# A change to a kernel

A Trainium2 kernel in raw Bass. Each change is traced through the code before it is run; then its result is given, and at the end why.

## The inputs

From the reference program:

~~~python
kernel_name = 'mk_conv_seq_d2_conv_nchw512_6e242d'
~~~

The reference program's inputs, by name, type and shape:

~~~text
x: float32 [2, 512, 48, 48]
L0_conv_gn_w: float32 [512]
L0_conv_gn_b: float32 [512]
L0_conv_qkv_w: float32 [1536, 512]
L0_conv_qkv_b: float32 [1536]
L0_conv_proj_w: float32 [512, 512]
L0_conv_proj_b: float32 [512]
L1_conv_Wq: float32 [576, 512]
L1_conv_Wk: float32 [576, 512]
L1_conv_Wv: float32 [512, 512]
L1_conv_Wout: float32 [512, 512]
L1_conv_bout: float32 [512]
~~~

## The kernel

This version passes the check below. Parts that the changes do not touch are left out, as marked.

~~~python
from contextlib import ExitStack
import concourse.bass as bass
from concourse import mybir
F32 = mybir.dt.float32
F32R = mybir.dt.float32r
ALU = mybir.AluOpType
ACT = mybir.ActivationFunctionType
AX = mybir.AxisListType
P = 128
SIDE = 48
B, C, HW = 2, 512, SIDE * SIDE
T = B * HW
CT = C // P
D = 64
PAIRS = C // (2 * D)
GROUP = C // 32
CH = 384
NCH = T // CH
TT = CH // P
KT = HW // P
JB = HW // CH
KC = KT // 3
SLOTS = 2 * KC
NB = B * PAIRS * JB
# ... lines 25 to 42 stand in the diff
    return ctx.enter_context(nc.sbuf_tensor(name, shape, dt))
def norm_buffers(ctx, nc, psum, x_sb, par, gmat):
    N = B * CT
    gn = {"x": x_sb, "par": par, "gmat": gmat, "mean": psum[:, 6, 0:N], "pvar": psum[:, 7, 0:N],
          "stats": sb_(ctx, nc, "gn_stats", [P, N, JB, 6]), "mv": sb_(ctx, nc, "gn_mv", [P, N, 2])}
    for name in ("dif", "var", "sd", "rstd", "tmp", "scale", "shift"):
        gn[name] = sb_(ctx, nc, f"gn_{name}", [P, N])
    for name in ("parts_done", "tiles_done", "mean_mm", "dev_done", "var_mm", "var_done", "root_done", "step"):
        gn[name + "_sem"] = ctx.enter_context(nc.semaphore(name))
    gn["x_in"] = [ctx.enter_context(nc.semaphore(f"x_in{n}")) for n in range(N)]
    return gn
def norm_part(nc, dve, gn, n, j):
    b, c = divmod(n, CT)
    if j == 0:
        dve.wait_ge(gn["x_in"][n], 16)
    nc.vector.bn_stats(gn["stats"][:, n, j, :], gn["x"][:, c, b * HW + j * CH:b * HW + (j + 1) * CH])\
        .then_inc(gn["parts_done_sem"], 1)
def norm_tiles(nc, dve, gn, b):
    dve.wait_ge(gn["parts_done_sem"], CT * JB * (b + 1))
# ... lines 62 to 77 left out
def norm_scale(nc, dve, gn, b):
    s = slice(b * CT, (b + 1) * CT)
    dif, var, sd, rs, tmp = [gn[k][:, s] for k in ("dif", "var", "sd", "rstd", "tmp")]
    mean, pvar, scale, shift = [gn[k][:, s] for k in ("mean", "pvar", "scale", "shift")]
# ... lines 82 to 89 left out
    in_turn(nc.vector.tensor_tensor(dif, gn["mv"][:, s, 0], mean, ALU.subtract))
# ... lines 91 to 101 left out
    in_turn(nc.vector.tensor_tensor(scale, rs, gn["par"]["gn_w"], ALU.mult))
    in_turn(nc.vector.tensor_tensor(tmp, scale, mean, ALU.mult))
    in_turn(nc.vector.tensor_tensor(shift, gn["par"]["gn_b"], tmp, ALU.subtract))
    assert done[0] == (b + 1) * NORM_STEPS
def first_norm_stage(nc, gn, x_d, small, weights, w_in):
    with ExitStack() as ctx:
        small_in = ctx.enter_context(nc.semaphore("small_in"))
        block = ctx.enter_context(nc.Block())
        @block.sync
        def _(sp):
            def load_x(n):
                b, c = divmod(n, CT)
                sp.dma_start(gn["x"][:, c, b * HW:(b + 1) * HW],
                             x_d[c * P:(c + 1) * P, b * HW:(b + 1) * HW]).then_inc(gn["x_in"][n], 16)
            for n in range(CT):
                load_x(n)
                if n == 0:
                    for dst, src in small:
                        sp.dma_start(dst, src).then_inc(small_in, 16)
            for n, (dst, src) in enumerate(weights):
                sp.dma_start(dst, src).then_inc(w_in[n], 16)
# ... lines 123 to 133 left out
        def _(dve):
            for n in range(CT):
                for j in range(JB):
# ... lines 137 to 139 left out
def out_projection(nc, bank, w, att):
    for c in range(CT):
        mm = nc.tensor.matmul(bank, w[c], att[:, c, :], start=(c == 0), stop=(c == CT - 1))
    return mm
def qkv_stage(nc, name, psum, bufs, weights, w_in, qkv, norm=None, out_proj=None):
    with ExitStack() as ctx:
        def sem(n):
            return ctx.enter_context(nc.semaphore(f"{name}_{n}"))
        xc, att, res, hl, vo = bufs["xc"], bufs["att"], bufs["res"], bufs["hl"], bufs["vo"]
        emb, bias, bv = qkv["emb"], qkv["bias"], qkv["bv"]
        if out_proj:
            att_in = [out_proj["early"]["att_in"], sem("att_in1")]
            res_in = [out_proj["early"]["res_in"], sem("res_in1")]
        xc_ready = sem("xc_ready")
        out_mm = sem("out_mm")
        qk_mm = sem("qk_mm")
        v_mm = sem("v_mm")
        summed = sem("summed")
        high_done = sem("high_done")
        low_done = sem("low_done")
        v_done = sem("v_done")
        q_stored, k_stored = sem("q_stored"), sem("k_stored")
        v_stored = [sem(f"v_stored{p}") for p in range(2)]
        x_stored = [sem(f"x_stored{p}") for p in range(2)]
        emb_mm, emb_copied = sem("emb_mm"), sem("emb_copied")
        emb_dve, emb_pool = sem("emb_dve"), sem("emb_pool")
        block = ctx.enter_context(nc.Block())
        MT = 2 * CT
        def qk_bank(m):
            return psum[:, m % 4, 0:CH]
        def v_bank(p, tt):
            return psum[:, 4 + (TT * p + tt) % 2, 0:C]
        def out_bank(m):
            return psum[:, 6 + m % 2, 0:CH]
        def tokens(i):
            return bass.ds(i * CH, CH)
        def pairs_of_chunks(engine, pair):
            pair(0, False)
            with engine.Fori(1, NCH // 2 - 1) as it:
                pair(it, False)
            pair(NCH // 2 - 1, True)
        def add_embedding(engine, m):
            rows = bufs["emb_parts"][:, m, 0:SIDE].unsqueeze(2).broadcast_to([P, SIDE, SIDE])
            cols = bufs["emb_parts"][:, m, SIDE:2 * SIDE].unsqueeze(1).broadcast_to([P, SIDE, SIDE])
            return engine.tensor_tensor(bufs["emb_table"][:, m, :].rearrange("p (h w) -> p h w", h=SIDE),
                                        rows, cols, ALU.add)
        @block.sync
        def _(sp):
            def load_att(i, p):
                sp.dma_start(att[p][:, :, :], out_proj["att"].rearrange("(c p) t -> p c t", p=P)[:, :, tokens(i)])\
# ... lines 190 to 193 left out
            for dst, src, signal in weights:
                sp.dma_start(dst, src).then_inc(signal, 16)
# ... lines 196 to 198 left out
            def pair(it, last):
                for p in range(2):
                    i = 2 * it + p
                    if out_proj:
                        if not last:
                            sp.wait_ge(out_mm, CT * (i + 1))
                            load_att(i + 2, p)
                        sp.wait_ge(xc_ready, CT * (i + 1))
# ... lines 207 to 210 left out
                    for half, stored in ((0, q_stored), (1, k_stored)):
                        sp.wait_ge(low_done, MT * i + CT * (half + 1))
                        sp.dma_start(qkv["qk"].rearrange("m w p t -> p (m w) t")[:, half * MT:(half + 1) * MT, tokens(i)],
                                     hl[half].rearrange("p m w t -> p (m w) t")).then_inc(stored, 16)
                    sp.wait_ge(v_done, TT * (i + 1))
# ... lines 216 to 218 left out
            for p in range(2):
                if out_proj:
                    sp.wait_ge(x_stored[p], 16 * (NCH // 2))
                sp.wait_ge(v_stored[p], 16 * (NCH // 2))
            sp.wait_ge(q_stored, 16 * NCH)
            sp.wait_ge(k_stored, 16 * NCH)
        @block.tensor
        def _(pe):
# ... lines 227 to 235 left out
            if emb:
                pe.wait_ge(w_in[emb["w_at"]], 16)
                pe.wait_ge(w_in[emb["x_at"]], 16)
                for m in range(MT):
                    mm = nc.tensor.matmul(psum[:, 4 + m // 4, (m % 4) * P:(m % 4) * P + 2 * SIDE],
                                          emb["w"][:, m * P:(m + 1) * P], emb["x"][:, :], start=True, stop=True)
                mm.then_inc(emb_mm, 1)
# ... lines 243 to 246 left out
            def pair(it, last):
                for p in range(2):
                    i = 2 * it + p
                    pe.wait_ge(xc_ready, CT * (i + 1))
                    for m in range(MT):
# ... lines 252 to 255 left out
                        for c in range(CT):
                            mm = nc.tensor.matmul(qk_bank(m), qkv["w"][:, c, m * P:(m + 1) * P], xc[p][:, c, :],
                                                  start=(c == 0), stop=(c == CT - 1))
                        mm.then_inc(qk_mm, 1)
# ... lines 260 to 267 left out
                    for tt in range(TT):
# ... lines 269 to 272 left out
                        for c in range(CT):
                            mm = nc.tensor.matmul(v_bank(p, tt), xc[p][:, c, tt * P:(tt + 1) * P], qkv["wv"][:, c, :],
                                                  start=(c == 0), stop=(c == CT - 1))
                        mm.then_inc(v_mm, 1)
# ... lines 277 to 280 left out
        def _(act):
            if emb:
                act.wait_ge(emb_mm, 1)
                nc.scalar.activation(bufs["emb_parts"][:, :, :].rearrange("p (a m) t -> p a m t", a=2),
                                     psum[:, 4:6, :].rearrange("p a (m t) -> p a m t", m=4)[:, :, :, 0:2 * SIDE],
                                     ACT.Copy).then_inc(emb_copied, 1)
            def pair(it, last):
                for p in range(2):
# ... lines 289 to 301 left out
                    if norm and is_block(i, 1):
                        norm_root(nc, act, norm, 1)
# ... lines 304 to 311 left out
        def _(dve):
            def input_chunk(i, p):
                if out_proj:
                    dve.wait_ge(res_in[p], 16 * (i // 2 + 1))
                if not is_block(i, 0, 1):
# ... lines 317 to 319 left out
                for c in range(CT):
# ... lines 321 to 325 left out
                    else:
                        n = bass.ds(i // JB * CT + c, 1)
                        d = nc.vector.tensor_scalar(xc[p][:, c, :], norm["x"][:, c, tokens(i)], norm["scale"][:, n],
                                                    norm["shift"][:, n], ALU.mult, ALU.add)
# ... lines 330 to 338 left out
            def pair(it, last):
                for p in range(2):
                    i = 2 * it + p
                    for m in range(MT):
                        half, mt = divmod(m, CT)
                        high, low = hl[half][:, mt, 0, :], hl[half][:, mt, 1, :].bitcast(F32R)
                        if emb:
                            if is_block(i, 0):
                                dve.wait_ge((emb_dve, emb_pool)[m % 2], m // 2 + 1)
                            dve.wait_ge(qk_mm, MT * i + m + 1)
                            if not (is_block(i, 0) and m < 2):
                                dve.wait_ge(low_done, MT * i + m - 1)
                            nc.vector.tensor_tensor(bufs["sum"][m % 2][:, :], qk_bank(m),
                                                    emb_of(i, m), ALU.add).then_inc(summed, 1)
                            dve.wait_ge(high_done, MT * i + m + 1)
                            nc.vector.tensor_tensor(low, bufs["sum"][m % 2][:, :], high, ALU.subtract)\
                                .then_inc(low_done, 1)
                        else:
                            dve.wait_ge(high_done, MT * i + m + 1)
                            nc.vector.scalar_tensor_tensor(out=low, in0=qk_bank(m), scalar=bias[:, m:m + 1], in1=high,
                                                           op0=ALU.add, op1=ALU.subtract).then_inc(low_done, 1)
                        if norm and is_block(i, 1):
                            for k in range(m * CT * JB // MT, (m + 1) * CT * JB // MT):
                                norm_part(nc, dve, norm, CT + k // JB, k % JB)
                    if norm and is_block(i, 1):
                        norm_tiles(nc, dve, norm, 1)
                    if not (last and p == 1):
                        input_chunk(i + 1, 1 - p)
                    if norm and is_block(i, 1):
                        norm_scale(nc, dve, norm, 1)
                    for tt in range(TT):
                        if tt == 0 and not is_block(i, 0, 1):
                            dve.wait_ge(v_stored[p], 16 * it)
                        dve.wait_ge(v_mm, TT * i + tt + 1)
                        if bv is not None and is_block(i, 0):
# ... lines 374 to 379 left out
            def emb_of(i, m):
                return bufs["emb_table"][:, m, bass.ds(i % JB * CH, CH)]
            pairs_of_chunks(dve, pair)
def output_stage(nc, name, psum, bufs, early, bias, att_d, res_d, out_d):
    with ExitStack() as ctx:
        def sem(n):
            return ctx.enter_context(nc.semaphore(f"{name}_{n}"))
        xc, att, res = bufs["xc"], bufs["att"], bufs["res"]
        w, w_in = early["w"], early["w_in"]
        att_in = [early["att_in"], sem("att_in1")]
        res_in = [early["res_in"], sem("res_in1")]
        out_mm, summed = sem("out_mm"), sem("summed")
        stored = [sem(f"stored{p}") for p in range(2)]
        block = ctx.enter_context(nc.Block())
        def rows(d, i):
            return d.rearrange("(c p) t -> p c t", p=P)[:, :, bass.ds(i * CH, CH)]
        def bank(p, m):
            return psum[:, CT * p + m, 0:CH]
        @block.sync
        def _(sp):
            sp.dma_start(att[1][:, :, :], rows(att_d, 1)).then_inc(att_in[1], 16)
            sp.dma_start(res[1][:, :, :], rows(res_d, 1)).then_inc(res_in[1], 16)
            with sp.Fori(0, NCH // 2 - 1) as it:
                for p in range(2):
                    i = 2 * it + p
                    sp.wait_ge(out_mm, CT * (i + 1))
                    sp.dma_start(att[p][:, :, :], rows(att_d, i + 2)).then_inc(att_in[p], 16)
                    sp.wait_ge(summed, CT * (i + 1))
                    sp.dma_start(res[p][:, :, :], rows(res_d, i + 2)).then_inc(res_in[p], 16)
        @block.scalar
        def _(act):
            with act.Fori(0, NCH // 2) as it:
                for p in range(2):
                    act.wait_ge(summed, CT * (2 * it + p + 1))
                    act.dma_start(rows(out_d, 2 * it + p), xc[p][:, :, :]).then_inc(stored[p], 16)
# ... lines 415 to 417 left out
        def _(pe):
            pe.wait_ge(w_in, 16)
            def pair(it):
                for p in range(2):
                    i = 2 * it + p
                    pe.wait_ge(att_in[p], 16 * (it + 1))
                    if not is_block(i, 0, 1):
# ... lines 425 to 429 left out
            with pe.Fori(1, NCH // 2) as it:
                pair(it)
        @block.vector
        def _(dve):
            def pair(it):
                for p in range(2):
                    i = 2 * it + p
                    dve.wait_ge(res_in[p], 16 * (it + 1))
                    if not is_block(i, 0, 1):
                        dve.wait_ge(stored[p], 16 * it)
                    for m in range(CT):
                        dve.wait_ge(out_mm, CT * i + m + 1)
                        nc.vector.scalar_tensor_tensor(out=xc[p][:, m, :], in0=bank(p, m), scalar=bias[:, m:m + 1],
                                                       in1=res[p][:, m, :], op0=ALU.add, op1=ALU.add)\
                            .then_inc(summed, 1)
            pair(0)
            with dve.Fori(1, NCH // 2) as it:
                pair(it)
def attention_stage(nc, name, psum, bufs, qk_d, v_d, att_d, next_loads):
    with ExitStack() as ctx:
# ... lines 450 to 458 stand in the diff
        scored = sem("scored")
# ... lines 460 to 466 stand in the diff
        pv_done = sem("pv_done")
        den_copied, pv_copied = sem("den_copied"), sem("pv_copied")
        spread = sem("spread")
        spread_copied = sem("spread_copied")
        inverted = sem("inverted")
        normed = sem("normed")
# ... lines 473 to 506 stand in the diff
                            qk_d[bass.ds(hp, 1), :, :, bass.ds(b * HW + j * CH, CH)]
# ... lines 508 to 514 stand in the diff
                                    qk_d[bass.ds(PAIRS + hp, 1), w, :, bass.ds(b * HW + c * CH, CH)]
# ... lines 516 to 522 stand in the diff
                                .rearrange("(a p) d -> p a d", p=P)).then_inc(v_in[c], 16)
            for p in range(2):
                sp.wait_ge(stored[p], 16 * (NB // (2 * B)))
            for dst, src, signal in next_loads:
# ... lines 527 to 568 stand in the diff
                            mm = nc.tensor.matmul(psum[r:r + 32, 7, 0:CH], ones[:, :],
# ... lines 570 to 741 stand in the diff
    qk_d = dram("qk_scratch", (2 * CT, 2, P, T))
    v_d = dram("v_scratch", (T, C))
# ... lines 744 to 752 stand in the diff
            return w.rearrange("(c p) n -> p c n", p=P)
        def chunk_bufs(c2, stage, early, qkv):
            def two(name, shape):
                return [sb_(c2, nc, f"{name}{i}_{stage}", shape) for i in range(2)]
            def second(name):
                return sb_(c2, nc, f"{name}1_{stage}", [P, CT, CH])
            return {"xc": two("xc", [P, CT, CH]),
                    "att": [early["att"], second("attc")] if early else None,
                    "res": [early["res"], second("resc")] if early else None,
                    "hl": two("hl", [P, CT, 2, CH]) if qkv else None,
                    "vo": two("vo", [P, TT, C]) if qkv else None}
        def rows(d, i):
            return d.rearrange("(c p) t -> p c t", p=P)[:, :, i * CH:(i + 1) * CH]
        def early_loads(c1, stage, w, res_d):
            early = {"w": sb_(c1, nc, f"wo_{stage}", [P, CT, C]), "att": sb_(c1, nc, f"attc0_{stage}", [P, CT, CH]),
                     "res": sb_(c1, nc, f"resc0_{stage}", [P, CT, CH])}
            for signal in ("w_in", "att_in", "res_in"):
                early[signal] = c1.enter_context(nc.semaphore(f"{signal}_{stage}"))
            return early, [(early["w"][:, :, :], weights(w), early["w_in"]),
                           (early["att"][:, :, :], rows(att_d, 0), early["att_in"]),
                           (early["res"][:, :, :], rows(res_d, 0), early["res_in"])]
        def attention(layer, next_loads):
            with ExitStack() as c2:
                psum = c2.enter_context(nc.psum_tensor(f"psum_att{layer}", [P, 8, 512], F32))
                def two(name, shape, dt=F32):
# ... lines 778 to 788 stand in the diff
        with ExitStack() as c1:
            x_sb = sb_(c1, nc, "x_sb", [P, CT, T])
            wq = sb_(c1, nc, "wq0", [P, CT, 3 * C])
            bv = sb_(c1, nc, "bv0", [P, C])
            psum = c1.enter_context(nc.psum_tensor("psum_0", [P, 8, 512], F32))
            gn = norm_buffers(c1, nc, psum, x_sb, par, gmat)
            w = weights(qkv_w)
            w_in = semaphores(c1, "l0", 3)
            first_norm_stage(nc, gn, x, [(const_sb[:, :], consts), (par_sb[:, :], params)],
                             [(wq[:, :, 0:2 * C], w[:, :, 0:2 * C]), (wq[:, :, 2 * C:3 * C], w[:, :, 2 * C:3 * C]),
                              (bv[:, :], qkv_bv.partition_broadcast(P))], w_in)
            qkv_stage(nc, "l0", psum, chunk_bufs(c1, "l0", None, True), [], w_in,
                      {"w": wq[:, :, 0:2 * C], "w_at": 0, "wv": wq[:, :, 2 * C:3 * C], "wv_at": 1,
                       "bias": par["qkv_b"], "bv": bv, "bv_at": 2, "emb": None, "qk": qk_d, "v": v_d}, norm=gn)
        with ExitStack() as c1:
            early, loads = early_loads(c1, "l1", proj_w, x)
            we = sb_(c1, nc, "we1", [P, 2 * C])
            em = sb_(c1, nc, "em1", [P, 2 * SIDE])
            we_in, em_in, wq_in, wv_in = semaphores(c1, "l1", 4)
            attention(0, [(we[:, :], w1e, we_in), (em[:, :], emb, em_in)] + loads)
            wq = sb_(c1, nc, "wq1", [P, CT, 2 * C])
            wv = sb_(c1, nc, "wv1", [P, CT, C])
            bufs = chunk_bufs(c1, "l1", early, True)
            bufs["emb_parts"] = sb_(c1, nc, "emb_parts", [P, 2 * CT, 2 * SIDE])
            bufs["emb_table"] = sb_(c1, nc, "emb_table", [P, 2 * CT, HW])
            bufs["sum"] = [sb_(c1, nc, f"qk_sum{n}", [P, CH]) for n in range(2)]
            psum = c1.enter_context(nc.psum_tensor("psum_1", [P, 8, 512], F32))
            qkv_stage(nc, "l1", psum, bufs,
# ... lines 817 to 822 left out
        with ExitStack() as c1:
            early, loads = early_loads(c1, "l2", wout, h_d)
            attention(1, loads)
            psum = c1.enter_context(nc.psum_tensor("psum_2", [P, 8, 512], F32))
            output_stage(nc, "l2", psum, chunk_bufs(c1, "l2", early, False), early, par["bout"], att_d, h_d, out)
def position_embedding(np):
    f = np.float32
    n, side = 16, SIDE
    lx = np.log2(np.maximum(np.arange(side * n), 1).astype(f))
    lx[0] = -2.0
    lx = lx.reshape(side, n).T * np.arange(1, n + 1, dtype=f)[:, None]
    freq = np.stack([np.cos(lx), np.sin(lx)], 1).reshape(2 * n, side)
    xx = np.arange(0, n * side, dtype=f).reshape(side, n).T
    th = (np.arange(n, dtype=f) + f(0.5))[:, None] * xx / f(side * n) * f(6.283185307179586)
    time = np.stack([np.cos(th), np.sin(th)], 1).reshape(2 * n, side)
    e = np.zeros((P, 2 * side), f)
    e[0:2 * n, 0:side] = freq
    e[2 * n:4 * n, side:] = time
    return e
def constants(np):
    f = np.float32
    sel = np.zeros((P, P), f)
    for e in range(2):
# ... lines 846 to 852 stand in the diff
    import concourse.bacc as bacc
    from concourse.bass_utils import run_bass_kernel_spmd
    def cols(v):
        return np.asarray(v).reshape(-1, P).T
    qkv_w = np.asarray(L0_conv_qkv_w).reshape(8, D, 3, C).transpose(3, 2, 0, 1).reshape(C, 3 * C)
    qkv_b = np.asarray(L0_conv_qkv_b).reshape(8, D, 3).transpose(2, 0, 1).reshape(3 * C)
    wqk = np.concatenate([np.asarray(L1_conv_Wq), np.asarray(L1_conv_Wk)], 1)
    we = np.zeros((P, 2 * C), np.float32)
    we[0:D] = wqk[C:C + D]
    arrays = {
        "x": np.asarray(x).transpose(1, 0, 2, 3).reshape(C, T),
        "params": np.concatenate([cols(L0_conv_gn_w), cols(L0_conv_gn_b), cols(qkv_b[0:2 * C]),
                                  cols(L0_conv_proj_b), cols(L1_conv_bout)], 1),
        "qkv_w": qkv_w,
        "qkv_bv": qkv_b[2 * C:3 * C],
        "proj_w": np.asarray(L0_conv_proj_w).T,
        "w1": wqk[0:C], "w1v": np.asarray(L1_conv_Wv), "w1e": we,
        "wout": np.asarray(L1_conv_Wout),
        "emb": position_embedding(np),
        "consts": constants(np),
    }
    nc = bacc.Bacc("TRN2", target_bir_lowering=False, num_devices=1)
    arrays = {f"in_{k}": np.ascontiguousarray(v) for k, v in arrays.items()}
# ... lines 876 to 879 left out
    y = np.asarray(r.results[0]["out_y"])
    return np.ascontiguousarray(y.reshape(C, B, 48, 48).transpose(1, 0, 2, 3))
~~~

## The check

Each version is built for the chip and then run in the instruction-level simulator with its race detector on. The run must end, and the outputs must be finite and agree with the reference within bounds. A version can fail by a data race, a semaphore race, a deadlock, NaN or inf, wrong values, a read of memory that it has not written, or a refusal by the build. The simulator fills memory that was never written with NaN and refuses most reads of bytes that still belong to an earlier tile.

## Change 1, to the kernel above

~~~diff
--- before.py
+++ after.py
@@ -25,18 +25,18 @@
 SCALE = float(D) ** -0.5
 GN_EPS = 1e-5
 NORM_STEPS = 10
-SHIFT_DVE = 208
-EXP_LAG = 8
-PV_LAG = SLOTS + 5
-PV_COUNTS = [2, 2, 2, 2, 1, 2, 1, 1, 2, 1, 1, 1]
-PV_TILES = [list(range(sum(PV_COUNTS[:v]), sum(PV_COUNTS[:v + 1]))) for v in range(SLOTS)]
-SCORES_FIRST = ()
-DEN_AT = SLOTS - KT // 2
-SPREAD_AT = 1
-LAST_USE = [max(max(v for v in range(SLOTS) if set(PV_TILES[v]) & {3 * c, 3 * c + 1, 3 * c + 2}),
-                DEN_AT + (3 * c + 2) // 2) for c in range(KC)]
-INVERT_AT = [0, 1, 2, 4, 5, 6]
+SHIFT_DVE = 128
+SHIFT_LAG = 15
+EXP_LAG = 16
+PV_LAG = 18
+PV_TILES = [[0, 1], [2], [3, 4], [5], [6, 7], [8], [9, 10], [11], [12, 13], [14], [15, 16, 17], []]
+DEN_PAIRS = [[], [0], [], [1, 2], [], [3], [], [4, 5], [], [6], [], [7, 8]]
+PV_END = 10
+FREE_AT = [3, 3, 7, 7, 11, 11]
+REDUCE_AT, BROADCAST_AT, SPREAD_AT = 0, 2, 8
+INVERT_AT = [9, 12, 12, 13, 13, 14]
 PARTS = len(INVERT_AT)
+NORM_AT, STORE_AT = 3, 4
 def is_block(t, *numbers):
     return isinstance(t, int) and t in numbers
 def sb_(ctx, nc, name, shape, dt=F32):
@@ -450,9 +450,9 @@
         def sem(n):
             return ctx.enter_context(nc.semaphore(f"{name}_{n}"))
         kst, qst, vst, prob = bufs["kst"], bufs["qst"], bufs["vst"], bufs["prob"]
-        run, fold, mx = bufs["run"], bufs["fold"], bufs["mx"]
+        run, fold, mx, mcol = bufs["run"], bufs["fold"], bufs["mx"], bufs["mcol"]
         den, dsp, pvr, rec, ob = bufs["den"], bufs["dsp"], bufs["pvr"], bufs["rec"], bufs["ob"]
-        ones, sel = bufs["ones"], bufs["sel"]
+        ones, sel, ident = bufs["ones"], bufs["sel"], bufs["ident"]
         q_in = [sem(f"q_in{p}") for p in range(2)]
         k_in = [sem(f"k_in{c}") for c in range(KC)]
         v_in = [sem(f"v_in{c}") for c in range(KC)]
@@ -460,7 +460,9 @@
         copied = sem("copied")
         maxed = sem("maxed")
         folded = sem("folded")
-        reducing = sem("reducing")
+        turned = sem("turned")
+        reduced = sem("reduced")
+        broadcast = sem("broadcast")
         mx_ready = sem("mx_ready")
         dve_shifted, pool_shifted = sem("dve_shifted"), sem("pool_shifted")
         exp_done = sem("exp_done")
@@ -473,34 +475,52 @@
         stored = [sem(f"stored{p}") for p in range(2)]
         block = ctx.enter_context(nc.Block())
         def scored_count(g):
-            return SLOTS + g + 1
+            return 2 * SLOTS + g + 1
         def pv_count(t, v):
             return 2 * SLOTS + SLOTS * t + v + 1
-        def shifted_count(g):
-            return SLOTS + g + 1
         def maxed_count(t, s):
-            return (SLOTS - 2) * t + s - s // KC
-        def normed_count(t):
-            return t + 2
-        def s_bank(g):
-            return psum[:, 3 * (g % 2):3 * (g % 2) + 3, 0:CH]
+            return (SLOTS - 2) * t + s - 1
+        def unit(t, e):
+            return 2 * t + e + 1
+        def before(t, n):
+            return isinstance(t, int) and t < n
+        def live(t):
+            return not isinstance(t, int) or 0 <= t < NB
+        def s_bank(s):
+            return psum[:, 3 * (s % 2):3 * (s % 2) + 3, 0:CH]
+        def spare(s):
+            return psum[:, 3 * (s % 2):3 * (s % 2) + 3, CH:512]
+        def spare_bank(s, r):
+            return psum[:, 3 * (s % 2) + r, CH:512]
         pv_bank = psum[:, 6, 0:CH]
         den_bank = psum[:, 7, 0:CH]
         def chunk_of(par, s):
-            e, c = divmod(s, KC)
+            c, e = divmod(s, 2)
             return prob[par][:, e, 3 * c:3 * c + 3, :]
-        def parity(par, s):
-            return (par + s // SLOTS) % 2, s % SLOTS
-        def shift_part(engine, x, e, q0, q1):
-            return engine.tensor_tensor(x[:, :, q0:q1], x[:, :, q0:q1],
-                                        mx[e][:, q0:q1].unsqueeze(1).broadcast_to([P, 3, q1 - q0]), ALU.subtract)
+        def three(x):
+            return x.rearrange("p (r q) -> p r q", r=3)
+        def behind(t, par, s, lag):
+            d = (lag - s + SLOTS - 1) // SLOTS
+            return t - d, (par + d) % 2, s - lag + d * SLOTS
+        def shift_part(engine, par, s, q0, q1):
+            x = chunk_of(par, s)
+            m = mx[par][s % 2][:, q0:q1].unsqueeze(1).broadcast_to([P, 3, q1 - q0])
+            return engine.tensor_tensor(x[:, :, q0:q1], x[:, :, q0:q1], m, ALU.subtract)
+        def blocks(engine, body):
+            for t in range(4):
+                body(t, t % 2)
+            with engine.Fori(0, (NB - 4) // 2) as it:
+                for p in range(2):
+                    body(2 * it + 4 + p, p)
+            for t in range(NB, NB + 3):
+                body(t, t % 2)
         @block.sync
         def _(sp):
             with sp.Fori(0, B) as b, sp.Fori(0, PAIRS) as hp:
                 pair = b * PAIRS + hp
                 for j in range(JB):
                     t = pair * JB + j
-                    sp.wait_ge(scored, scored_count(SLOTS * t - SLOTS - 1))
+                    sp.wait_ge(scored, scored_count(SLOTS * (t - 1) - 1))
                     for half in range(2):
                         sp.dma_start(
                             qst[j % 2][half * D:(half + 1) * D, :, :].bitcast(F32),
@@ -508,7 +528,7 @@
                             .rearrange("m w (e p) t -> p (m w e) t", e=2)).then_inc(q_in[j % 2], 16)
                     if j == 0:
                         for c in range(KC):
-                            sp.wait_ge(scored, scored_count(SLOTS * (t - 1) + KC + c))
+                            sp.wait_ge(scored, scored_count(SLOTS * (t - 1) + 2 * c + 1))
                             for w in range(2):
                                 sp.dma_start(
                                     kst[w * D:(w + 1) * D, :, c * CH:(c + 1) * CH].bitcast(F32),
@@ -516,7 +536,7 @@
                                     .rearrange("m (e p) t -> p (m e) t", e=2)).then_inc(k_in[c], 16)
                     if j == 1:
                         for c in range(KC):
-                            sp.wait_ge(pv_done, pv_count(t - 2, LAST_USE[c]))
+                            sp.wait_ge(pv_done, pv_count(t - 2, 2 * c + 1))
                             sp.dma_start(
                                 vst[:, 3 * c:3 * c + 3, :],
                                 v_d[bass.ds(b * HW + c * CH, CH), bass.ds(hp * P, P)]
@@ -527,42 +547,55 @@
                 sp.dma_start(dst, src).then_inc(signal, 16)
         @block.tensor
         def _(pe):
-            pe.sem_inc(scored, SLOTS)
+            pe.sem_inc(scored, 2 * SLOTS)
             pe.sem_inc(pv_done, 2 * SLOTS)
+            def bank_free(t, s):
+                if not before(t, 1) or s >= 2:
+                    pe.wait_ge(copied, SLOTS * t + s - 1 if live(t) else SLOTS * NB)
+                if not before(t, 1) and s in (BROADCAST_AT + 2, BROADCAST_AT + 3) and live(t - 1):
+                    pe.wait_ge(mx_ready, unit(t - 1, s - BROADCAST_AT - 2))
+                if not before(t, 2) and s == SPREAD_AT + 2 and live(t - 2):
+                    pe.wait_ge(spread_copied, t - 1)
+            def turn(t, s, e):
+                pe.wait_ge(folded, 2 * unit(t, e))
+                for r in range(3):
+                    mm = nc.tensor.transpose(spare_bank(s, r), fold[e][:, r * P:(r + 1) * P], ident)
+                mm.then_inc(turned, 1)
+            def broadcast_max(t, s, e):
+                pe.wait_ge(reduced, unit(t, e))
+                for r in range(3):
+                    mm = nc.tensor.transpose(spare_bank(s, r), mcol[e][:, r:r + 1].broadcast_to([P, P]), ident)
+                mm.then_inc(broadcast, 1)
+            def spread_den(t, s):
+                pe.wait_ge(den_copied, t + 1)
+                for r in range(3):
+                    mm = nc.tensor.matmul(spare_bank(s, r), sel, den[:, r * P:(r + 1) * P], start=True, stop=True)
+                mm.then_inc(spread, 1)
             def scores(t, par, s):
-                bp, bs = parity(par, s)
-                blk = t + s // SLOTS
-                g = SLOTS * t + s
-                e, c = divmod(bs, KC)
-                if bs == 0:
-                    pe.wait_ge(q_in[bp], 32 * (blk // 2 + 1))
+                c, e = divmod(s, 2)
+                if s == 0:
+                    pe.wait_ge(q_in[par], 32 * (t // 2 + 1))
                 if e == 0:
-                    pe.wait_ge(k_in[c], 32 * (blk // JB + 1))
-                if not (is_block(t, 0) and s < 2):
-                    pe.wait_ge(copied, g - 1)
+                    pe.wait_ge(k_in[c], 32 * (t // JB + 1))
                 for k in range(3):
                     for w in range(2):
                         mm = nc.tensor.matmul(psum[:, 3 * (s % 2) + k, 0:CH],
                                               kst[:, e, (3 * c + k) * P:(3 * c + k + 1) * P],
-                                              qst[bp][:, 2 * w + e, :], start=(w == 0), stop=(w == 1))
+                                              qst[par][:, 2 * w + e, :], start=(w == 0), stop=(w == 1))
                 mm.then_inc(scored, 1)
-            def spread_den(t):
-                pe.wait_ge(den_copied, t + 1)
-                nc.tensor.matmul(den_bank, sel[:, :], den[:, :], start=True, stop=True).then_inc(spread, 1)
             def weigh(t, par, v):
-                if v == 0:
+                if v == 0 and not before(t, 1):
                     pe.wait_ge(pv_copied, t)
                 for kt in PV_TILES[v]:
                     if kt % 3 == 0:
                         pe.wait_ge(v_in[kt // 3], 16 * (t // JB + 1))
-                        pe.wait_ge(exp_done, SLOTS * t + KC + kt // 3 + 1)
+                        pe.wait_ge(exp_done, SLOTS * t + 2 * (kt // 3) + 2)
                     for e in range(2):
                         mm = nc.tensor.matmul(psum[e * D:(e + 1) * D, 6, 0:CH], vst[:, kt, e * D:(e + 1) * D],
                                               prob[par][:, e, kt, :], start=(kt == 0), stop=(kt == KT - 1))
-                if v >= DEN_AT:
-                    j = v - DEN_AT
-                    if j == 0:
-                        pe.wait_ge(spread_copied, t)
+                for j in DEN_PAIRS[v]:
+                    if j == 0 and not before(t, 1):
+                        pe.wait_ge(den_copied, t)
                     for e in range(2):
                         for odd in range(2):
                             r = 64 * e + 32 * odd
@@ -570,172 +603,160 @@
                                                   prob[par][:, e, 2 * j + odd, :], start=(j == 0),
                                                   stop=(j == KT // 2 - 1), tile_position=(0, r))
                 mm.then_inc(pv_done, 1)
-            def body(t, par, n_scores=SLOTS):
-                for v in range(SLOTS):
-                    if v < n_scores and v in SCORES_FIRST:
-                        scores(t, par, PV_LAG + v)
-                    if v == SPREAD_AT and not is_block(t, 0):
-                        spread_den(t - 1)
-                    weigh(t, par, v)
-                    if v < n_scores and v not in SCORES_FIRST:
-                        scores(t, par, PV_LAG + v)
-            for s in range(PV_LAG):
-                scores(0, 0, s)
-            body(0, 0)
-            with pe.Fori(0, (NB - 4) // 2) as it:
-                for p in range(2):
-                    body(2 * it + 1 + p, 1 - p)
-            for t in range(NB - 3, NB):
-                body(t, t % 2, n_scores=max(0, min(SLOTS, SLOTS * (NB - t) - PV_LAG)))
-            spread_den(NB - 1)
+            def body(t, par):
+                for s in range(SLOTS):
+                    bank_free(t, s)
+                    if not before(t, 1) and live(t - 1):
+                        if s in (REDUCE_AT, REDUCE_AT + 1):
+                            turn(t - 1, s, s - REDUCE_AT)
+                        if s in (BROADCAST_AT, BROADCAST_AT + 1):
+                            broadcast_max(t - 1, s, s - BROADCAST_AT)
+                    if not before(t, 2) and live(t - 2) and s == SPREAD_AT:
+                        spread_den(t - 2, s)
+                    if live(t):
+                        scores(t, par, s)
+                    tv, pv, v = behind(t, par, s, PV_LAG)
+                    if live(tv):
+                        weigh(tv, pv, v)
+            blocks(pe, body)
         @block.scalar
         def _(act):
             def copy(t, par, s):
-                bp, bs = parity(par, s)
-                blk = t + s // SLOTS
-                g = SLOTS * t + s
-                if bs % KC == 0:
-                    act.wait_ge(scored, scored_count(g))
+                c, e = divmod(s, 2)
+                if c == 0:
+                    act.wait_ge(scored, scored_count(SLOTS * t + s))
+                    if not before(t, 1):
+                        act.wait_ge(reduced, unit(t - 1, e))
                 else:
-                    act.wait_ge(maxed, maxed_count(blk, bs))
-                act.wait_ge(pv_done, pv_count(blk - 2, LAST_USE[bs % KC]))
-                nc.scalar.activation(chunk_of(bp, bs), s_bank(s), ACT.Copy).then_inc(copied, 1)
+                    act.wait_ge(maxed, maxed_count(t, s))
+                if not before(t, 2):
+                    act.wait_ge(pv_done, pv_count(t - 2, FREE_AT[c]))
+                nc.scalar.activation(chunk_of(par, s), s_bank(s), ACT.Copy).then_inc(copied, 1)
+            def copy_max(t, par, s, e):
+                act.wait_ge(broadcast, unit(t, e))
+                if not before(t, 2):
+                    act.wait_ge(dve_shifted, SLOTS * (t - 2) + SLOTS - 1 + e)
+                    act.wait_ge(pool_shifted, SLOTS * (t - 2) + SLOTS - 1 + e)
+                nc.scalar.activation(three(mx[par][e][:, :]), spare(s), ACT.Copy).then_inc(mx_ready, 1)
             def exponential(t, par, s):
-                act.wait_ge(dve_shifted, shifted_count(SLOTS * t + s))
-                act.wait_ge(pool_shifted, shifted_count(SLOTS * t + s))
+                act.wait_ge(dve_shifted, SLOTS * t + s + 1)
+                act.wait_ge(pool_shifted, SLOTS * t + s + 1)
                 x = chunk_of(par, s)
                 nc.scalar.activation(x, x, ACT.Exp, scale=SCALE).then_inc(exp_done, 1)
-            def evacuate(t, par):
+            def copy_weighted(t, par):
+                act.wait_ge(pv_done, pv_count(t, PV_END))
+                if not before(t, 2):
+                    act.wait_ge(normed, t - 1)
+                nc.scalar.activation(pvr[par][:, :], pv_bank, ACT.Copy).then_inc(pv_copied, 1)
+            def copy_den(t):
                 act.wait_ge(pv_done, pv_count(t, SLOTS - 1))
-                if not is_block(t, 0):
-                    act.wait_ge(normed, normed_count(t - 2))
-                nc.scalar.activation(pvr[par][:, :], pv_bank, ACT.Copy).then_inc(pv_copied, 1)
-                act.wait_ge(spread, t)
+                if not before(t, 1):
+                    act.wait_ge(spread, t)
                 nc.scalar.activation(den[:, :], den_bank, ACT.Copy).then_inc(den_copied, 1)
-            def copy_spread(t):
+            def copy_spread(t, s):
                 act.wait_ge(spread, t + 1)
-                act.wait_ge(inverted, PARTS * t)
-                nc.scalar.activation(dsp[:, :], den_bank, ACT.Copy).then_inc(spread_copied, 1)
+                if not before(t, 1):
+                    act.wait_ge(inverted, PARTS * t)
+                nc.scalar.activation(three(dsp[:, :]), spare(s), ACT.Copy).then_inc(spread_copied, 1)
             def store(t, par):
                 pair = t // JB
                 pair_row, j_off = (pair % PAIRS) * P, (pair // PAIRS) * HW + (t % JB) * CH
-                act.wait_ge(normed, normed_count(t))
+                act.wait_ge(normed, t + 1)
                 act.dma_start(att_d[bass.ds(pair_row, P), bass.ds(j_off, CH)], ob[par][:, :])\
                     .then_inc(stored[par], 16)
-            def body(t, par, n_copies=SLOTS):
-                for k in range(SLOTS):
-                    if k == PV_LAG - 2 - EXP_LAG and not is_block(t, 0):
-                        evacuate(t - 1, 1 - par)
-                    if k < n_copies:
-                        copy(t, par, EXP_LAG + k)
-                    if k == PV_LAG - EXP_LAG and not is_block(t, 0):
-                        copy_spread(t - 1)
-                    exponential(t, par, k)
-                if not is_block(t, 0, 1):
-                    store(t - 2, par)
-            for s in range(EXP_LAG):
-                copy(0, 0, s)
-            for t in range(2):
-                body(t, t)
-            with act.Fori(0, (NB - 4) // 2) as it:
-                for p in range(2):
-                    body(2 * it + 2 + p, p)
-            body(NB - 2, 0)
-            body(NB - 1, 1, n_copies=SLOTS - EXP_LAG)
-            store(NB - 2, 0)
-            evacuate(NB - 1, 1)
-            copy_spread(NB - 1)
-            store(NB - 1, 1)
+            def body(t, par):
+                for s in range(SLOTS):
+                    te, pe_, se = behind(t, par, s, EXP_LAG)
+                    if live(te):
+                        exponential(te, pe_, se)
+                    if s == 5 and not before(t, 2) and live(t - 2):
+                        copy_weighted(t - 2, par)
+                    if s == 6 and not before(t, 2) and live(t - 2):
+                        copy_den(t - 2)
+                    if live(t):
+                        copy(t, par, s)
+                    if s in (BROADCAST_AT, BROADCAST_AT + 1) and not before(t, 1) and live(t - 1):
+                        copy_max(t - 1, 1 - par, s, s - BROADCAST_AT)
+                    if s == SPREAD_AT and not before(t, 2) and live(t - 2):
+                        copy_spread(t - 2, s)
+                    if s == STORE_AT and not before(t, 3) and live(t - 3):
+                        store(t - 3, 1 - par)
+            blocks(act, body)
             for p in range(2):
                 act.wait_ge(stored[p], 16 * (NB // 2))
         @block.gpsimd
         def _(pool):
-            pool.sem_inc(pool_shifted, SLOTS)
             with pool.Fori(0, NB // 2) as it:
                 for par in range(2):
                     t = 2 * it + par
-                    for e in range(2):
-                        u = 2 * t + e
-                        pool.wait_ge(folded, 2 * (u + 1))
-                        pool.wait_ge(dve_shifted, shifted_count(KC * (u - 1) - 1))
-                        pool.wait_ge(pool_shifted, shifted_count(KC * (u - 1) - 1))
-                        pool.sem_inc(reducing, 1)
-                        nc.gpsimd.partition_all_reduce(mx[e][:, :], fold[e][:, :], P, bass.bass_isa.ReduceOp.max)\
-                            .then_inc(mx_ready, 1)
-                        for c in range(KC):
-                            pool.wait_ge(mx_ready, u + 1)
-                            pool.wait_ge(copied, SLOTS * t + KC * e + c + 1)
-                            shift_part(nc.gpsimd, chunk_of(par, KC * e + c), e, SHIFT_DVE, CH)\
-                                .then_inc(pool_shifted, 1)
+                    for s in range(SLOTS):
+                        if s < 2:
+                            pool.wait_ge(mx_ready, unit(t, s))
+                        pool.wait_ge(copied, SLOTS * t + s + 1)
+                        shift_part(nc.gpsimd, par, s, SHIFT_DVE, CH).then_inc(pool_shifted, 1)
         @block.vector
         def _(dve):
-            def maximum(t, par, s, first_units=False):
-                g = SLOTS * t + s
-                bp, bs = parity(par, s)
-                e, c = divmod(bs, KC)
-                u = 2 * t + s // KC
-                if c == 0:
-                    return
+            def reduce(t, s, e):
+                dve.wait_ge(turned, unit(t, e))
+                if live(t + 1):
+                    dve.wait_ge(scored, scored_count(SLOTS * (t + 1) + s))
+                if not before(t, 1):
+                    dve.wait_ge(broadcast, unit(t - 1, e))
+                nc.vector.tensor_reduce(mcol[e][:, :], spare(s), AX.X, ALU.max).then_inc(reduced, 1)
+            def maximum(t, par, s):
+                c, e = divmod(s, 2)
                 r = run[e]
-                dve.wait_ge(scored, scored_count(g))
-                before = maxed_count(t + s // SLOTS, bs) - 1
+                dve.wait_ge(scored, scored_count(SLOTS * t + s))
                 if c == 1:
-                    dve.wait_ge(copied, g)
-                    if not (first_units and s < SLOTS):
-                        dve.wait_ge(folded, 2 * (u - 1))
-                    other = chunk_of(bp, bs - 1)
+                    dve.wait_ge(copied, SLOTS * t + s - 1)
+                    if not before(t, 1):
+                        dve.wait_ge(folded, 2 * unit(t - 1, e))
+                    other = chunk_of(par, s - 2)
                 else:
-                    dve.wait_ge(maxed, before)
+                    dve.wait_ge(maxed, maxed_count(t, s - 2))
                     other = r[:, :, :]
                 nc.vector.tensor_tensor(r[:, :, :], s_bank(s), other, ALU.max).then_inc(maxed, 1)
                 if c == KC - 1:
-                    dve.wait_ge(maxed, before + 1)
-                    if not (first_units and s < SLOTS):
-                        dve.wait_ge(mx_ready, u - 1)
+                    dve.wait_ge(maxed, maxed_count(t, s))
+                    if not before(t, 1):
+                        dve.wait_ge(turned, unit(t - 1, e))
                     nc.vector.tensor_tensor(fold[e][:, :], r[:, 0, :], r[:, 1, :], ALU.max).then_inc(folded, 1)
-                    dve.wait_ge(folded, 2 * u + 1)
+                    dve.wait_ge(folded, 2 * unit(t, e) - 1)
                     nc.vector.tensor_tensor(fold[e][:, :], fold[e][:, :], r[:, 2, :], ALU.max).then_inc(folded, 1)
             def shift(t, par, s):
-                dve.wait_ge(mx_ready, 2 * t + s // KC + 1)
+                if s < 2:
+                    dve.wait_ge(mx_ready, unit(t, s))
                 dve.wait_ge(copied, SLOTS * t + s + 1)
-                shift_part(nc.vector, chunk_of(par, s), s // KC, 0, SHIFT_DVE).then_inc(dve_shifted, 1)
+                shift_part(nc.vector, par, s, 0, SHIFT_DVE).then_inc(dve_shifted, 1)
             def invert(t, part):
                 dve.wait_ge(spread_copied, t + 1)
-                dve.wait_ge(normed, normed_count(t - 1))
+                if not before(t, 1):
+                    dve.wait_ge(normed, t)
                 q = slice(part * CH // PARTS, (part + 1) * CH // PARTS)
                 nc.vector.reciprocal(rec[:, q], dsp[:, q]).then_inc(inverted, 1)
             def norm(t, par):
                 dve.wait_ge(inverted, PARTS * (t + 1))
                 dve.wait_ge(pv_copied, t + 1)
-                if not is_block(t, 0, 1):
+                if not before(t, 2):
                     dve.wait_ge(stored[par], 16 * (t // 2))
                 nc.vector.tensor_tensor(ob[par][:, :], pvr[par][:, :], rec[:, :], ALU.mult).then_inc(normed, 1)
-            def body(t, par, n_max=SLOTS):
-                for k in range(SLOTS):
-                    if k < n_max:
-                        maximum(t, par, EXP_LAG + k, first_units=is_block(t, 0))
-                    if not is_block(t, 0, 1):
-                        for part in range(PARTS):
-                            if INVERT_AT[part] == k:
-                                invert(t - 2, part)
-                        if k == INVERT_AT[-1] + 1:
-                            norm(t - 2, par)
-                    shift(t, par, k)
-            dve.sem_inc(dve_shifted, SLOTS)
-            dve.sem_inc(normed, 1)
-            for s in range(EXP_LAG):
-                maximum(0, 0, s, first_units=True)
-            for t in range(2):
-                body(t, t)
-            with dve.Fori(0, (NB - 4) // 2) as it:
-                for p in range(2):
-                    body(2 * it + 2 + p, p)
-            body(NB - 2, 0)
-            body(NB - 1, 1, n_max=SLOTS - EXP_LAG)
-            for t in (NB - 2, NB - 1):
-                for part in range(PARTS):
-                    invert(t, part)
-                norm(t, t % 2)
+            def body(t, par):
+                for s in range(SLOTS):
+                    if s in (REDUCE_AT, REDUCE_AT + 1) and not before(t, 1) and live(t - 1):
+                        reduce(t - 1, s, s - REDUCE_AT)
+                    if live(t) and s >= 2:
+                        maximum(t, par, s)
+                    ts, ps, ss = behind(t, par, s, SHIFT_LAG)
+                    if live(ts):
+                        shift(ts, ps, ss)
+                    for part in range(PARTS):
+                        if INVERT_AT[part] == s and not before(t, 2) and live(t - 2):
+                            invert(t - 2, part)
+                        if INVERT_AT[part] == s + SLOTS and not before(t, 3) and live(t - 3):
+                            invert(t - 3, part)
+                    if s == NORM_AT and not before(t, 3) and live(t - 3):
+                        norm(t - 3, 1 - par)
+            blocks(dve, body)
 def program(nc, x, params, qkv_w, qkv_bv, proj_w, w1, w1v, w1e, wout, emb, consts, out):
     def dram(name, shape, dt=F32):
         return nc.dram_tensor(name, shape, dt, kind="Internal").ap()
@@ -744,9 +765,10 @@
     att_d = dram("att_scratch", (C, T))
     h_d = dram("h_scratch", (C, T))
     with ExitStack() as ctx:
-        const_sb = sb_(ctx, nc, "const_sb", [P, 32 + P + P])
+        const_sb = sb_(ctx, nc, "const_sb", [P, 32 + 3 * P])
         par_sb = sb_(ctx, nc, "par_sb", [P, 2 * CT + 2 * CT + CT + CT])
         ones, sel, gmat = const_sb[:, 0:32], const_sb[:, 32:32 + P], const_sb[:, 32 + P:32 + 2 * P]
+        ident = const_sb[:, 32 + 2 * P:32 + 3 * P]
         par = {"gn_w": par_sb[:, 0:CT], "gn_b": par_sb[:, CT:2 * CT], "qkv_b": par_sb[:, 2 * CT:4 * CT],
                "proj_b": par_sb[:, 4 * CT:5 * CT], "bout": par_sb[:, 5 * CT:6 * CT]}
         def weights(w):
@@ -778,11 +800,12 @@
                     return [sb_(c2, nc, f"{name}{i}_{layer}", shape, dt) for i in range(2)]
                 bufs = {"kst": sb_(c2, nc, f"kst_{layer}", [P, 2, HW], F32R), "qst": two("qst", [P, 4, CH], F32R),
                         "vst": sb_(c2, nc, f"vst_{layer}", [P, KT, P]), "prob": two("prob", [P, 2, KT, CH]),
-                        "run": two("run", [P, 3, CH]), "fold": two("fold", [P, CH]), "mx": two("mx", [P, CH]),
+                        "run": two("run", [P, 3, CH]), "fold": two("fold", [P, CH]),
+                        "mx": [two(f"mx{p}", [P, CH]) for p in range(2)], "mcol": two("mcol", [P, 3]),
                         "den": sb_(c2, nc, f"den_{layer}", [P, CH]), "dsp": sb_(c2, nc, f"dsp_{layer}", [P, CH]),
                         "pvr": two("pvr", [P, CH]),
                         "rec": sb_(c2, nc, f"rec_{layer}", [P, CH]), "ob": two("ob", [P, CH]),
-                        "ones": ones, "sel": sel}
+                        "ones": ones, "sel": sel, "ident": ident}
                 attention_stage(nc, f"att{layer}", psum, bufs, qk_d, v_d, att_d, next_loads)
         def semaphores(c1, stage, n):
             return [c1.enter_context(nc.semaphore(f"w_in{i}_{stage}")) for i in range(n)]
@@ -846,7 +869,7 @@
         sel[64 * e, 64 * e:64 * e + 64] = 1
         sel[64 * e + 32, 64 * e:64 * e + 64] = 1
     g = np.kron(np.eye(P // GROUP, dtype=f), np.full((GROUP, GROUP), 1.0 / GROUP, f))
-    return np.ascontiguousarray(np.concatenate([np.ones((P, 32), f), sel, g], 1))
+    return np.ascontiguousarray(np.concatenate([np.ones((P, 32), f), sel, g, np.eye(P, dtype=f)], 1))
 def kernel(x, L0_conv_gn_w, L0_conv_gn_b, L0_conv_qkv_w, L0_conv_qkv_b, L0_conv_proj_w, L0_conv_proj_b,
            L1_conv_Wq, L1_conv_Wk, L1_conv_Wv, L1_conv_Wout, L1_conv_bout):
     import numpy as np
~~~

### Trace

1. The diff, in order.
- Constants: new lags (`SHIFT_LAG` 15, `EXP_LAG` 16, `PV_LAG` 18), `PV_TILES`, `DEN_PAIRS`, `FREE_AT`, slot numbers for reduce, broadcast, spread, invert, norm and store.
- Attention header: buffers `mcol`, `ident`; semaphores `turned`, `reduced`, `broadcast` replace `reducing`.
- Helpers: `scored` preload 24, slot order `c, e = divmod(s, 2)`, `spare` = columns 384:512 of the score banks, `behind`, `blocks`.
- SP: new waits before the q, k and v loads.
- PE: `bank_free`, `turn`, `broadcast_max` (transposes into `spare_bank`), `spread_den` into `spare_bank`.
- ACT: `copy_max`, `copy_weighted`, `copy_den`, `copy_spread` out of `spare`.
- Pool: `partition_all_reduce` removed, shifts only. DVE: `reduce` added.
- Program: `const_sb` grows by an identity; `mx` becomes four tiles.

Sizes: KT 18, KC 6, SLOTS 12, JB 6, NB 48, CH 384. Slot s uses banks 0-2 (even) or 3-5 (odd).

2. Operands. Transposes are fp32 [128,128] into PSUM columns 384:512, aligned words. `ident` comes in through `consts`, which `constants` widens to 32+384 columns. `mcol[e][:, r:r+1].broadcast_to([P, P])` is a zero-step transpose input. The Trainium skill does not say whether TensorE takes it, so a refusal stays open. Growth is two [P,384] fp32 tiles plus 512 B, about 3.6 KiB; the total is not summed here. Pool touches only SBUF. The transposes and `spread_den` precede `scores` in a slot, and the score group opens with `start=(w == 0)` and nothing between its two matmuls, so the written-bits hold.

3. Loops. `blocks` runs t = 0..3, then 4..47 (22 trips × 2, parity p = t%2), then 48..50. `behind` with lag 18 gives d=2, v=s+6 for s<6 and d=1, v=s−6 for s≥6. Lag 15 gives d=2, ss=s+9 for s<3, else d=1, ss=s−3. Lag 16 gives d=2 for s<4, else se=s−4. Every (t, v) is visited once. `weigh` at v=11 has empty `PV_TILES` but `DEN_PAIRS` [7,8], so `mm` is defined.

4. May PE write a bank group while readers of slot g−2 are busy? `bank_free` waits `copied ≥ 12t+s−1`, which is the copy of g−2. That copy waits `maxed_count(t, s)` = 10t+s−1 for s≥2; maxima come at s=2..11, so (0,2) is count 1 and the count is right. For s<2 the copy waits `reduced ≥ unit(t−1, e)`, which covers DVE's read of `spare`. At s=4,5 PE waits `mx_ready` for `copy_max` at s=2,3; at s=10, `spread_copied ≥ t−1`. `reduce` waits `scored` of the same slot, so it does not meet the score matmuls. `copy_max` and `copy_spread` follow `copy(t, s)` on ACT's strict FIFO, and that copy waited on `maxed`, so PE and DVE have left the banks. Closed for live t.

5. The same in the tail, t=48, where `scores` and `copy` are absent. PE s=0,1: `turn(47)` after `copied ≥ 576`. PE s=2: `broadcast_max` writes spare banks 0-2 after `reduced ≥ unit(47,0)`, which covers the reduce on those banks; s=3 does the same for banks 3-5. s=4,5 wait `mx_ready`. s=8: `spread_den(46)` writes banks 0-2 after that. t=49, s=8: `spread_den(47)` follows the wait at (48,10), `spread_copied ≥ 47`, which is `copy_spread(46)`. No overlap remains.

6. Small buffers. `fold[e]`: the rewrite waits `turned ≥ unit(t−1,e)`, and `turn` waits `folded ≥ 2·unit(t,e)` (2 for e=0, 4 for e=1). `mcol[e]`: `reduce` waits `broadcast ≥ unit(t−1,e)`. `mx[par][e]`: the rewrite waits shifted ≥ 12(t−2)+11+e, the last shift with that e (s=10+e). Shifts wait `mx_ready` at s<2 only, and later shifts on that engine inherit the wait. `run[e]`: c=1 waits `folded ≥ 2·unit(t−1,e)`. DVE's read `chunk_of(par, s−2)` waits `copied ≥ 12t+s−1`, and Pool's in-place shift of that chunk comes after `mx_ready`, which descends from `folded` and `maxed`. All have a line.

7. `prob[par]` overwritten by `copy(t, s)`: `FREE_AT[c]`. c=0 holds kt 0-2, read by PV at v=0,1 and by den pairs 0 (v=1) and 1 (v=3), so 3. c=1 (kt 3-5): PV v=2,3, pairs 1,2 at v=3, so 3. c=2 (6-8): pair 4 at v=7. c=3 (9-11): kt 11 at v=7, pair 5 at v=7. c=4,5: pairs 7,8 at v=11. Den reads need exp: pair 2 (kt 4,5) at v=3 follows the c=1 wait at v=2; pair 5 follows kt 9 at v=6; pair 8 follows kt 15 at v=10. The exp wait 12t+2c+2 covers both e. MATMULs complete in program order per the Trainium skill (TensorE: Matmul & The Clock Gate), so one `pv_done` count covers the earlier ones.

8. SP loads. q: `scored ≥ 24+12(t−1)`, real count 12(t−1), so all of block t−2. k: real count 12(t−1)+2c+2, slot 2c+1 of block t−1. v, issued at j=1: `pv_count(t−2, 2c+1)`, where t−2 is the last block of the previous pair. The last PV read of chunk c is kt 3c+2, at v=1,3,5,7,9 and 10 (≤11). At t=1 the largest value is 24−12+12 = 24, equal to the preload. Shared `q_in` and `k_in` waits take the full 32.

9. Banks 6 and 7. `copy_weighted` waits v=10, the last PV matmul; v=11 writes bank 7 only. `weigh(t, 0)` waits `pv_copied ≥ t`; pair 0 waits `den_copied ≥ t`. `den`: `copy_den(t)` waits `spread ≥ t`. `dsp`: waits `inverted ≥ 6t`. `rec`: `invert` waits `normed ≥ t`. Part 0 of t runs at (t+2, 9), the rest at (t+3, 0..2), `norm` at (t+3, 3), so counts stay in block order. `pvr[par]`: `normed ≥ t−1` is norm(t−2).

10. Deadlock, block T, each wait against its producer's slot.
- PE (T,0) `turn` needs DVE (T−1,10), which needs earlier scores and `turn` at PE (T−1,0). DVE `reduce` (T,0) needs PE `scores` (T,0), issued after `turn`.
- PE (T,2) needs `copy`(T,0), which needs `reduce`(T,0); ACT's exp(T−2,8) ahead of it needs the shift at DVE (T−1,11).
- PE `weigh`(T−2,6) at s=0 needs exp(T−2,7) at ACT (T−1,11); v=10 at s=4 needs exp(T−2,11) at ACT (T,3); `weigh`(T−1,0) at s=6 needs exp(T−1,1) and `copy_weighted` at ACT (T,5), which needs PE (T,4).
- ACT `copy`(T,s): `FREE_AT` 3 and 7 are PE (T−1,9) and (T,1); 11 is PE (T,5), needed from s=8.
- `copy_den` at (T,6) needs PE (T,5); PE (T,7) needs it. It precedes `copy`(T,6), needed by PE (T,8).
- ACT (T,4) exp(T−1,0) needs DVE `shift` at (T,3), which needs `copy_max` at (T,2). `store`(T−3) at (T,4) needs `norm` at DVE (T,3); DVE's `maximum`(T,3) needs `copy`(T,1).
- SP: k loads for t wait on block t−1 scores, which need nothing later from SP. v chunk 5 waits `weigh`(t−2,11) at PE (t,5), and PE needs chunk 0 at (t,6) and q of t+1 at (t+1,0), both later.
Every producer sits earlier in its stream than the consumer's dependents.

11. Values. `turn` puts queries r·128.. on partitions; the reduce over X gives the max per query into [P,3]; the broadcast transpose gives out[i,j] = mcol[j,r], which `three(mx)` lays at q = 128r+j. `dsp` is laid out the same way. The stage ends with ACT waiting `stored ≥ 16·24`.

12. Weighing. No unordered access, count error or cycle follows from the printed lines. The riskiest new access is the PE write into the spare columns of banks that DVE and ACT also read; it is closed by `bank_free` with its `copied`, `mx_ready` and `spread_copied` waits, and by `act.wait_ge(reduced, unit(t - 1, e))`. The open points are the zero-step transpose input and the unsummed SBUF total. The forecast is a pass.

Verdict before the run: it passes the check (chance of passing: 66 in 100).

### Result

The version passed the check. It also gave the right result on a Trainium2 chip.

## Why change 1 passed

A near version deadlocked:

~~~text
DeadlockException: Deadlock detected!
simulate(): machine quiescent with 5 timeline(s) still parked — deadlock:
  The program has branches, so an instruction said to be still to come may never run.
  Core 0: PE is stuck at I-2836 (EventSemaphore): att0_spread_copied (Sem174) is 48 and must be >= 49. Everything found on this core that adds to it has run; ACT I-3565 (Activation, kernel.py:660) is the last in program order.
[cut]
~~~

From that version to this one:

~~~diff
--- before.py
+++ after.py
@@ -555,5 +555,5 @@
                 if not before(t, 1) and s in (BROADCAST_AT + 2, BROADCAST_AT + 3) and live(t - 1):
                     pe.wait_ge(mx_ready, unit(t - 1, s - BROADCAST_AT - 2))
-                if not before(t, 2) and s == SPREAD_AT + 2:
+                if not before(t, 2) and s == SPREAD_AT + 2 and live(t - 2):
                     pe.wait_ge(spread_copied, t - 1)
             def turn(t, s, e):
~~~

The easiest place to break is the tail of `blocks`, `for t in range(NB, NB + 3)`, where t runs 48, 49, 50 and most producers have stopped. The rule comes from the code: a wait in the tail may ask only for a count that live blocks produce.

`copy_spread(t - 2, s)` runs only under `live(t - 2)`, so ACT adds to `spread_copied` once for each of blocks 0 to 47, 48 in all. In `bank_free`, `pe.wait_ge(spread_copied, t - 1)` at `s == SPREAD_AT + 2` asks for 47 at t=48, 48 at t=49 and 49 at t=50. The added `and live(t - 2)` drops the last one, since block 48 does not exist. The near version lacked it, and the message matches: PE stuck at I-2836, `att0_spread_copied` "is 48 and must be >= 49", with ACT I-3565 (Activation), likely the last `copy_spread`, already run.

The neighbouring waits are bounded the same way: `copied` is capped at `SLOTS * NB` = 576, and the `mx_ready` wait carries `live(t - 1)`. Dropping the wait at t=50 loses no ordering, because PE runs no `scores`, `weigh`, transpose or `spread_den` in that block. The waits at t=48 and t=49 stay; the first keeps `spread_den(47)` off banks 0-2 until `copy_spread(46)` has read them.

The trace in hindsight. One figure is off, without effect on the result: the SBUF growth in step 2 is 2 × 1536 + 512 = 3584 B per partition, or 3608 B with the two `mcol` tiles it omits, about 3.5 KiB rather than 3.6.

Steps 4 and 5 decided it: they closed the spare-column accesses with the `bank_free` waits, for live blocks and for t=48 and t=49. The gap is t=50: step 5 stopped before it, and step 10 checked a generic block, so `live(t - 2)`, which keeps the wait at 48 rather than 49, was never tested.

Step 2 left two doubts, the zero-step transpose input `mcol[e][:, r:r + 1].broadcast_to([P, P])` and the SBUF total that it did not form. The build accepted both, and the right result on the chip settles them for this kernel.

To carry over. When a change runs all engines through one software-pipelined loop with extra drain blocks, evaluate every wait at each drain block up to the last and compare it with the total that the guarded producers can reach. In the tail, a wait needs a liveness guard under which its count is still produced, such as that of the instruction that increments its semaphore, or a cap at that total.
